# A change to a kernel

A Trainium2 kernel in raw Bass. Each change is traced through the code before it is run; then its result is given, and at the end why.

## The inputs

From the reference program:

~~~python
kernel_name = 'mk_decoder_preln_d2_seqx_r8_3070c4'
~~~

The reference program's inputs, by name, type and shape:

~~~text
x: float32 [4, 256, 256]
ctx_1024: float32 [4, 256, 128]
fside_BxSx2_0: float32 [4, 256, 2]
L0_attn_w_qkv: float32 [768, 256]
L0_attn_b_qkv: float32 [768]
L0_attn_w_out: float32 [256, 256]
L0_attn_b_out: float32 [256]
L0_xattn_Wq: float32 [128, 128]
L0_xattn_bq: float32 [128]
L0_xattn_Wk: float32 [128, 128]
L0_xattn_bk: float32 [128]
L0_ffn_weight1: bfloat16 [704, 256]
L0_ffn_weight2: bfloat16 [704, 256]
L0_ffn_weight3: bfloat16 [256, 704]
L1_attn_W_in: float32 [3080, 256]
L1_attn_conv_w: float32 [2560, 4]
L1_attn_conv_b: float32 [2560]
L1_attn_A: float32 [8]
L1_attn_D: float32 [8]
L1_attn_dt_bias: float32 [8]
L1_attn_norm_weight: float32 [512]
L1_attn_W_out: float32 [256, 512]
L1_xattn_Wq: float32 [256, 256]
L1_xattn_Wkv: float32 [128, 512]
L1_xattn_Wout: float32 [256, 256]
L1_xattn_bout: float32 [256]
L1_ffn_ln1_w: float32 [256]
L1_ffn_ln2_w: float32 [256]
L1_ffn_Wq: float32 [256, 4096]
L1_ffn_Wk: float32 [256, 512]
L1_ffn_Wv: float32 [256, 512]
L1_ffn_Wo: float32 [4096, 256]
L1_ffn_Wr: float32 [256, 32]
L1_ffn_expert_bias: float32 [32]
L1_ffn_Wg: float32 [32, 256, 128]
L1_ffn_Wu: float32 [32, 256, 128]
L1_ffn_Wd: float32 [32, 128, 256]
L1_ffn_Wsg: float32 [256, 128]
L1_ffn_Wsu: float32 [256, 128]
L1_ffn_Wsd: float32 [128, 256]
~~~

## The kernel

This version passes the check below. Parts that the changes do not touch are left out, as marked.

~~~python
from contextlib import ExitStack
import concourse.bass as bass
from concourse import mybir
F32 = mybir.dt.float32
BF16 = mybir.dt.bfloat16
F32R = mybir.dt.float32r
ALU = mybir.AluOpType
ACT = mybir.ActivationFunctionType
AX = mybir.AxisListType
P = 128
B = 4
S = 256
D = 256
T = B * S
# ... lines 15 to 17 left out
LN_EPS = 1e-5
# ... lines 19 to 29 left out
        self.ident = self.sb("ident", [P, P])
# ... lines 31 to 35 left out
        self.ps = ctx.enter_context(nc.psum_tensor("ps", [P, 8, BANK], F32))
    def sb(self, name, shape, dt=F32, ctx=None):
        return (ctx or self.ctx).enter_context(self.nc.sbuf_tensor(name, shape, dt))
    def sem(self, name):
        self.sems.append(self.nc.alloc_semaphore(name=name))
        return self.sems[-1]
# ... lines 42 to 45 left out
class Ahead:
    def __init__(self, core, name, src, kind="layer"):
        self.core, self.src, self.kind = core, src, kind
        self.s_stats, self.s_mv = core.sem(name + "_next_stats"), core.sem(name + "_next_moments")
        self.s_ve, self.s_rstd = core.sem(name + "_next_variances"), core.sem(name + "_next_rstds")
    def vector(self, e, b):
        core, a = self.core, slice(2 * b, 2 * b + 2)
        for t in (2 * b, 2 * b + 1):
            e.bn_stats(core.stats[:, t, :], self.src[:, t, :]).then_inc(self.s_stats, 1)
# ... lines 55 to 57 left out
    def gpsimd(self, e, b):
        core, a = self.core, slice(2 * b, 2 * b + 2)
        mean, var = core.mv[:, a, 0], core.mv[:, a, 1]
        n = 0
        def step(ins):
# ... lines 63 to 65 left out
            e.wait_ge(self.s_ve, {"layer": 1, "rms": 3, "both": 3}[self.kind] * b + n)
# ... lines 67 to 78 left out
class Norm:
    def __init__(self, core, name, ctx, banks, tiles_of=None):
        self.core, self.banks = core, banks
# ... lines 82 to 87 left out
        core = self.core
# ... lines 89 to 91 left out
    def tensor(self, e, pairs=range(NT // 2)):
        for pair in pairs:
# ... lines 94 to 102 left out
    def scalar(self, e):
        for pair in range(NT // 2):
            e.wait_ge(self.s_turned, pair + 1)
            bank = self.core.ps[:, self.banks[pair % 2], :].rearrange("p (k t) -> p k t", k=KD)
            e.activation(self.outT[:, :, pair * S:(pair + 1) * S], bank, ACT.Copy).then_inc(self.s_T, 1)
    def wait_T(self, e, pairs=NT // 2):
        e.wait_ge(self.s_T, pairs)
def small_head_attention(core, tag, nh, w, io, rope):
    nc, ps = core.nc, core.ps
# ... lines 112 to 116 left out
    HV = 32
# ... lines 118 to 125 left out
    S_BANK, T_BANK, AV_BANK, G_BANK, RING_BANK = 0, 2, 4, 5, 6
# ... lines 127 to 130 left out
    for at in range(FIRST, LAST):
# ... lines 132 to 147 left out
    with ExitStack() as ctx:
        sb = lambda n, s, dt=F32: core.sb(tag + n, s, dt, ctx)
        sem = lambda n: core.sem(tag + n)
# ... lines 151 to 154 left out
        wo = sb("wo", [P, KD, D])
# ... lines 156 to 171 left out
        s_wq, s_wk, s_wv, s_late = (sem(n) for n in ("wq_in", "wk_in", "wv_in", "late_in"))
# ... lines 173 to 188 left out
        s_gc, s_gt, s_rs, s_no = sem("group_copied"), sem("group_turned"), sem("inverse_sums"), sem("group_done")
# ... lines 190 to 203 left out
        src = (lambda k, a, b: ctxT[:, a:b]) if rope else (lambda k, a, b: normT[:, k, a:b])
# ... lines 205 to 226 left out
        def _(e):
            if not rope:
                x = io["x"].rearrange("(t p) d -> p t d", p=P)
                e.dma_start(core.x[:, 0:2, :], x[:, 0:2, :]).then_inc(s_x[0], 16)
                e.dma_start(core.ident[:], io["ident"]).then_inc(s_ident, 16)
# ... lines 232 to 235 left out
            else:
                for dst, name in ((bq, "bq"), (bk, "bk"), (bv, "bv")):
                    e.dma_start(dst[:], w[name].partition_broadcast(P)).then_inc(s_b, 16)
# ... lines 239 to 243 left out
            e.dma_start(bo[:], w["bo"].partition_broadcast(P)).then_inc(s_late, 16)
            e.dma_start(wo[:], w["o"].rearrange("(k p) o -> p k o", p=P)).then_inc(s_late, 16)
# ... lines 246 to 253 left out
        def _(e):
            if rope:
                e.tensor_copy(ident16[:], core.ident[:]).then_inc(s_id, 1)
# ... lines 257 to 265 left out
            if not rope:
                e.wait_ge(s_set, 1)
                for b in range(B):
                    pair = slice(2 * b, 2 * b + 2)
                    e.wait_ge(s_mv, 2 * b + 2)
                    e.tensor_scalar(ve[:, pair], mv[:, pair, 1], LN_EPS, None, ALU.add).then_inc(s_ve, 1)
                    e.wait_ge(s_ve, b + 1)
                    e.tensor_tensor(rstd[:, pair], ve[:, pair], core.minus_half[:, 0:2], ALU.pow).then_inc(s_rstd, 1)
                    if b == 0:
                        e.wait_ge(s_ident, 16)
                        e.tensor_copy(ident16[:], core.ident[:]).then_inc(s_id, 1)
# ... lines 277 to 284 left out
            for b in range(B):
# ... lines 286 to 293 left out
                if b == 0:
                    e.wait_ge(s_n, NT)
                    e.wait_ge(s_late, 32)
# ... lines 297 to 302 left out
        def _(e):
# ... lines 304 to 395 left out
            for at in range(FIRST, LAST):
# ... lines 397 to 405 left out
                for b in range(B):
# ... lines 407 to 430 left out
                    if at == shut(b) + 1:
                        e.wait_ge(s_late, 32)
# ... lines 433 to 437 left out
        def _(e):
# ... lines 439 to 445 left out
            def copy_group(u):
# ... lines 447 to 449 left out
                e.activation(attG[:, u % 2, :], ps[:, AV_BANK, 0:S], ACT.Copy).then_inc(s_gc, 1)
            def copy_maxima(c):
# ... lines 452 to 455 left out
                e.activation(nmaxT[:, c % 2, :], bank(r).bitcast(BF16)[0:4 * CU, 0:S], ACT.Copy).then_inc(s_mT, 1)
            def copy_turned(b, what, done):
                r = rounds[what, b]
                e.wait_ge(s_round, r + 1)
                e.activation(normT[:, :, b * S:(b + 1) * S], bank(r).rearrange("p (k t) -> p k t", k=KD),
                             ACT.Copy).then_inc(done, 1)
            def high(b, m):
# ... lines 463 to 465 left out
                e.activation(place(b, m, 0), heads(raw[:, m, :]), ACT.Copy).then_inc(s_hi[m], 1)
            def middle(b, m):
                e.wait_ge(s_rest[m], b + 1)
                e.activation(place(b, m, (3, 1)[m]), heads(rest[:, m, :]), ACT.Copy).then_inc(s_mid[m], 1)
            def copy_stack(b, c):
# ... lines 471 to 473 left out
                e.activation(stacks[0][0:HG * PITCH, 4 * c:4 * c + 4, b * S:(b + 1) * S], out[0:HG * PITCH],
                             ACT.Copy).then_inc(s_stk[0], 1)
# ... lines 476 to 504 left out
        def _(e):
# ... lines 506 to 528 left out
            def divide(u):
                b, g = u // UPB, u % UPB
                e.wait_ge(s_gt, u + 1)
                sums = ps[:, G_BANK, 0:S].rearrange("p (j h c) -> p j h c", j=2, c=HV)
                e.reciprocal(rsum[:, u % 2], sums[:, :, :, hd]).then_inc(s_rs, 1)
                e.wait_ge(s_rs, u + 1)
# ... lines 535 to 570 left out
            def take_values(b):
# ... lines 572 to 576 left out
                of = bank(r).rearrange("p (k h c) -> p k h c", k=2, c=hd)
                if rope:
                    e.tensor_copy(out, of).then_inc(s_vc, 1)
                else:
                    e.wait_ge(s_b, 48)
                    e.tensor_tensor(out, of, bv[:].rearrange("p (h c) -> p h c", c=hd)[:, None, :, :]
                                    .to_broadcast([P, 2, nh, hd]), ALU.add).then_inc(s_vc, 1)
# ... lines 584 to 653 left out
FF = 704
FT = (FF + P - 1) // P
NB = 64
NSB = 32
NG = D * FF // (NB * NSB)
# ... lines 659 to 666 left out
class Nf4:
    def __init__(self, core, ctx, dram, room):
        sb = lambda n, s, dt=BF16: core.sb("nf4_" + n, s, dt, ctx)
        self.core, self.dram = core, dram
        self.raw = sb("raw", [NG, 3, GW])
        self.turned = [sb("up0", [P, 4, 4 * NG]), sb("up1", [P, 4, 4 * NG]), sb("down", [P, 3, BANK])]
        self.scaled = [sb("scaled0", [P, 4, 4 * NG]), sb("scaled1", [P, 4, 4 * NG]), sb("scaled2", [P, 3, BANK])]
        self.spread = [sb("spread0", [P, 4, 4 * NG]), sb("spread1", [P, 4, 4 * NG]), sb("spread2", [P, 3, BANK])]
# ... lines 675 to 685 left out
        self.sums = sb("sums", [NG, 3], F32)
# ... lines 687 to 703 left out
        self.s_sum = core.sem("nf4_sums_ready")
# ... lines 705 to 713 left out
    def sync(self, e):
# ... lines 715 to 717 left out
        for m in range(3):
            e.dma_start(self.turned[m][:], self.dram[f"ffn_turned{m}"]).then_inc(self.s_turned, 16)
# ... lines 720 to 728 left out
    def gpsimd(self, e):
        e.memset(self.ones[:], 1.0).then_inc(self.s_ones, 1)
        e.tensor_copy(self.ident16[:], self.core.ident[:]).then_inc(self.s_ones, 1)
    def banks(self, m):
        return (4, 4, 3)[m], (4 * NG, 4 * NG, BANK)[m]
    def tensor_mean(self, e, mean_bank):
        ps = self.core.ps
        e.wait_ge(self.s_ones, 2)
        e.wait_ge(self.s_sum, 1)
        e.matmul(ps[0:NG, mean_bank, 0:3], self.ones[:], self.sums[:], start=True, stop=True)\
            .then_inc(self.s_mean, 1)
    def tensor(self, e, mean_bank, norm):
        ps, ident = self.core.ps, self.core.ident
# ... lines 742 to 746 left out
        def each(m, t):
            if m < 2:
                for i in range(16):
                    pick = self.pickU[:, i, :] if t == 0 else self.pickU16[:, t - 1, i, :]
                    yield pick, (self.turnedU if t == 0 else self.turnedU16)[:, m, :], i // 4, slice(i % 4 * NG, (i % 4 + 1) * NG)
            else:
                for f in range(FT):
                    pick = self.pickD[:, f, :] if t == 0 else self.pickD16[:, t - 1, f, :]
# ... lines 755 to 793 left out
    def scalar_copies(self, e, m, mean_bank):
        e.wait_ge(self.s_packT, 1 if m < 2 else 2)
        if m < 2:
            of = self.core.ps[0:96, mean_bank, 0:2 * NG].rearrange("p (m g) -> p m g", m=2)
            out = self.turnedU, self.turnedU16
        else:
            of = self.core.ps[0:33, 3, 0:D]
            out = self.turnedD, self.turnedD16
        for tile in out:
            e.activation(tile[:], of, ACT.Copy).then_inc(self.s_copied, 1)
    def scalar_spread(self, e, m):
        n, width = self.banks(m)
        e.wait_ge(self.s_spread, m + 1)
        e.activation(self.spread[m][:], self.core.ps[:, 0:n, 0:width], ACT.Copy).then_inc(self.s_spreadc, 1)
# ... lines 808 to 815 left out
    def vector_sums(self, e):
        e.tensor_reduce(self.sums[:], self.s1[:], AX.X, ALU.add).then_inc(self.s_sum, 1)
# ... lines 818 to 861 left out
def stage_cross_ffn_0(core, d):
    nc, ps = core.nc, core.ps
    with ExitStack() as ctx:
        sb = lambda n, s, dt=F32: core.sb("x0_" + n, s, dt, ctx)
        sem = lambda n: core.sem("x0_" + n)
# ... lines 867 to 878 left out
        sb = lambda n, s, dt=F32: core.sb("f0_" + n, s, dt, ctx)
        sem = lambda n: core.sem("f0_" + n)
# ... lines 881 to 898 left out
        def _(e):
            for dst, src in ((ctxT, "ctxT"), (wq, "x0_WqT"), (wk, "x0_WkT"), (bq, "x0_bq"), (bk, "x0_bk")):
                e.dma_start(dst[:], d[src]).then_inc(s_w, 16)
# ... lines 902 to 912 left out
        def _(e):
# ... lines 914 to 928 left out
            def turn(b):
# ... lines 930 to 933 left out
                for j in range(2):
                    for k in range(2):
                        mm = e.transpose(bank[:, k, j * P:(j + 1) * P],
                                         attn[:, b % 2, j * S + k * P:j * S + (k + 1) * P], core.ident[:])
# ... lines 938 to 988 left out
        def _(e):
# ... lines 990 to 1001 left out
            for m in range(2):
                e.wait_ge(nf4.s_w, m + 1)
                e.activation(upT[m][:].rearrange("p k f -> p (k f)"), nf4.back[m][:].rearrange("p c n -> p (c n)"),
                             ACT.Copy).then_inc(s_wc, 1)
# ... lines 1006 to 1009 left out
            e.activation(xH[:], norm1.outT[:], ACT.Copy).then_inc(s_xh, 1)
            e.wait_ge(nf4.s_w, 3)
            e.activation(downT[:].rearrange("p f n -> p (f n)"), nf4.back[2][:].rearrange("p c n -> p (c n)"),
                         ACT.Copy).then_inc(s_wc, 1)
            for i in range(2 * FT + 1):
# ... lines 1015 to 1020 left out
                if i >= 1:
                    half, f, n = (i - 1) // FT, (i - 1) % FT, size((i - 1) % FT)
                    e.wait_ge(s_h, i)
                    e.activation(hH[0:n, f, half * BANK:(half + 1) * BANK], h[0:n, (i - 1) % 2, :],
                                 ACT.Copy).then_inc(s_hh, 1)
# ... lines 1026 to 1093 left out
NHM = 8
HM = 64
DI = NHM * HM
NST = 128
CONV = DI + 2 * NHM * NST
CT = CONV // P
XT = DI // P
TAPS = 4
def stage_mamba_1(core, d):
    nc, ps = core.nc, core.ps
    ORDER = []
# ... lines 1105 to 1109 left out
    DT_AT, TURN_AT, RING, RR = 1, 8, 3, 3
    PAIRS = NHM // 2
    N = B * PAIRS
    SA, SB, CA, CB, Y, NORM, OUT = 0, 1, 2, 3, 4, 6, 7
    with ExitStack() as ctx:
        sb = lambda n, s, dt=F32: core.sb("m1_" + n, s, dt, ctx)
        sem = lambda n: core.sem("m1_" + n)
        mv, rstd, ahead = core.mv, core.rstd, Ahead(core, "m1", core.x)
        normed, lnT = sb("normed", [P, 4, D]), sb("ln_T", [P, KD, T])
        win = sb("win", [P, KD, DI + CONV + NHM])
        wo = sb("wo", [P, XT, D])
        conv_w, conv_b = sb("conv_w", [P, CT, TAPS]), sb("conv_b", [P, CT])
        bias_row, a_row = sb("bias_row", [P, NHM]), sb("a_row", [P, NHM])
        d_col, nw = sb("d_col", [P, XT]), sb("nw", [P, XT])
# ... lines 1124 to 1130 stand in the diff
        rest = sb("rest", [P, B, NHM])
        acc = sb("acc", [P, 2, T])
        xT, szT = sb("xT", [P, XT, T]), sb("szT", [P, XT, T])
        bT, cT = sb("bT", [P, NHM, T]), sb("cT", [P, NHM, T])
# ... lines 1135 to 1141 stand in the diff
        mixA = room[:, 1536:2560].rearrange("p (r j l) -> p r j l", r=2, j=2)
        mixB = room[:, 2560:3072].rearrange("p (r j l) -> p r j l", r=2, j=2)
        y = room[:, 3072:5120].rearrange("p (r q l) -> p r q l", r=2, q=PAIRS)
        yn = room[:, 5120:6144].rearrange("p (q l) -> p q l", q=PAIRS)
        sq = acc[:].rearrange("p r (q l) -> p r q l", q=PAIRS)
        s_small, s_wx, s_wb, s_wc, s_wz = (sem(n) for n in ("small_in", "w_x_in", "w_b_in", "w_c_in", "w_z_in"))
        s_const, s_late = sem("constants_in"), sem("late_in")
        s_set, s_round = sem("ident16_set"), sem("constants_rounded")
        s_n, s_tn, s_T = (sem("ln_" + n) for n in ("normed", "pair_turned", "pair_T"))
        s_pj, s_t3, s_cv, s_si, s_sz = (sem(n) for n in ("channels", "first_tap", "taps", "channels_silu", "z_silu"))
        s_dt, s_dtv, s_al = sem("dt_product"), sem("dt_step"), sem("a_low")
        s_xt, s_xd = sem("x_turned"), sem("x_scaled")
# ... lines 1154 to 1161 stand in the diff
        @block.sync
        def _(e):
            for src, dst in (("m1_A", a_row), ("m1_dt_bias", bias_row)):
                e.dma_start(dst[:], d[src].partition_broadcast(P)).then_inc(s_small, 16)
            e.dma_start(conv_w[:], d["m1_conv_w"]).then_inc(s_small, 16)
            e.dma_start(conv_b[:], d["m1_conv_b"]).then_inc(s_small, 16)
            e.dma_start(win[:, :, X0:B0], d["m1_winT"][:, :, X0:B0]).then_inc(s_wx, 16)
            e.dma_start(win[:, :, DT0:], d["m1_winT"][:, :, DT0:]).then_inc(s_wx, 16)
            e.dma_start(win[:, :, B0:C0], d["m1_winT"][:, :, B0:C0]).then_inc(s_wb, 16)
            e.dma_start(win[:, :, 0:X0], d["m1_winT"][:, :, 0:X0]).then_inc(s_wz, 16)
# ... lines 1172 to 1178 stand in the diff
            e.tensor_copy(ident16[:], core.ident[:]).then_inc(s_set, 1)
            e.wait_ge(s_dtv, 8)
            e.tensor_tensor(aL[:], a_dt[:], aH[:].bitcast(F32), ALU.subtract).then_inc(s_al, 1)
            e.wait_ge(s_const, 48)
            e.wait_ge(s_al, 1)
            for n in range(N + 4):
                b, q = n // PAIRS, n % PAIRS
                if n < N:
                    if n >= RR:
                        e.wait_ge(s_seg, n - RR + 1)
                    for part, a in enumerate((aH, aL)):
                        of = a[:, 2 * b:2 * b + 2, 2 * q:2 * q + 2, None].bitcast(F32)
                        ins = e.tensor_tensor(R[:, n % RR, part], tri[:, None, None, 0:P].to_broadcast([P, 2, 2, P]),
                                              of.to_broadcast([P, 2, 2, P]), ALU.mult)
                    ins.then_inc(s_R, 1)
                if n >= 8 and n % PAIRS == 0 or n == N + 3:
                    b = (n - 8) // PAIRS if n < N + 3 else B - 1
                    e.wait_ge(s_var, b + 1)
                    e.tensor_tensor(rs[:].rearrange("p t h -> p (t h)"), var[:].rearrange("p t h -> p (t h)"),
                                    core.minus_half[:, 0:2 * NHM], ALU.pow).then_inc(s_rs, 1)
# ... lines 1199 to 1201 left out
        def _(e):
            def turn(pair):
# ... lines 1204 to 1207 left out
                for j in range(2):
                    for k in range(KD):
                        mm = e.transpose(bank[:, k, j * P:(j + 1) * P], normed[:, 2 * (pair % 2) + j, k * P:(k + 1) * P],
                                         core.ident[:])
                mm.then_inc(s_tn, 1)
            def channels(i, half):
                kind, c = ORDER[i]
                at = (c if kind == "z" else XT + c) * P
                for k in range(KD):
                    mm = e.matmul(ps[:, 2 * (i % RING) + half, :], win[:, k, at:at + P],
                                  lnT[:, k, half * BANK:(half + 1) * BANK], start=(k == 0), stop=(k == KD - 1))
                return mm
            def turn_x(m):
# ... lines 1221 to 1223 left out
                for t in range(4):
                    at = (m % 2 * 4 + t) * P
                    mm = e.transpose(ps[:, 6, t * P:(t + 1) * P], xT[:, m // 2, at:at + P], core.ident[:])
# ... lines 1227 to 1229 left out
            for i, (kind, c) in enumerate(ORDER):
                if i >= RING:
                    was, of = ORDER[i - RING]
                    e.wait_ge(*((s_cv, 3 * (of + 1)) if was == "conv" else (s_sz, of + 1)))
                e.wait_ge(*((s_wz, 16) if kind == "z" else (s_wx, 32) if c < XT else (s_wb, 16) if c < XT + NHM else (s_wc, 16)))
# ... lines 1235 to 1242 left out
                if i == DT_AT:
                    for t in range(NT):
                        for k in range(KD):
                            mm = e.matmul(ps[:, 7, t * NHM:(t + 1) * NHM], lnT[:, k, t * P:(t + 1) * P], win[:, k, DT0:],
# ... lines 1247 to 1255 left out
            two = lambda a: a[:, None, :].to_broadcast([P, 2, P])
# ... lines 1257 to 1271 left out
            def products(n):
                b, q = n // PAIRS, n % PAIRS
                if b == 0:
                    e.wait_ge(s_si, XT + NHM + 2 * q + 2)
# ... lines 1276 to 1286 left out
            def outputs(n):
                b, q = n // PAIRS, n % PAIRS
# ... lines 1289 to 1291 left out
                place = lambda j, a: ps[HM * j:HM * (j + 1), Y + n % 2, a]
                of = lambda j, t: xdt[:, 2 * b + t, (2 * q + j) * HM:(2 * q + j + 1) * HM]
                for j in range(2):
                    e.matmul(place(j, slice(0, S)), of(j, 0), mixA[:, n % 2, j, :], start=True, stop=False)
                for j in range(2):
# ... lines 1297 to 1325 stand in the diff
                e.wait_ge(s_yn, PAIRS * (b + 1))
                for t in range(2):
                    for q in range(PAIRS):
                        mm = e.matmul(ps[:, OUT, t * D:(t + 1) * D], yn[:, q, t * P:(t + 1) * P], wo[:, q, :],
                                      start=(q == 0), stop=(q == PAIRS - 1))
# ... lines 1331 to 1333 left out
            e.wait_ge(s_cv, 3 * (CT - 2))
            for n in range(N + 8):
                if n < N:
                    growths(n)
# ... lines 1338 to 1356 stand in the diff
        @block.scalar
        def _(e):
            def silu(c):
                e.wait_ge(s_cv, 3 * (c + 1))
                out = xT[:, c, :] if c < XT else bT[:, c - XT, :] if c < XT + NHM else cT[:, c - XT - NHM, :]
                e.activation(out, acc[:, c % 2, :], ACT.Silu).then_inc(s_si, 1)
            for pair in range(NT // 2):
                e.wait_ge(s_tn, pair + 1)
                e.activation(lnT[:, :, pair * S:(pair + 1) * S], ps[:, 6 + pair % 2, :].rearrange("p (k t) -> p k t", k=KD),
                             ACT.Copy).then_inc(s_T, 1)
            e.wait_ge(s_small, 64)
            for i, (kind, c) in enumerate(ORDER):
# ... lines 1369 to 1387 left out
                if c == 7:
                    e.wait_ge(s_dtv, 7)
                    e.activation(aH[:], a_dt[:], ACT.Copy).then_inc(s_dtv, 1)
                if c == 9:
                    e.wait_ge(s_const, 48)
                    e.activation(afterR[:], after[:], ACT.Copy).then_inc(s_round, 1)
                    e.activation(ones[:], tri[:, P:2 * P], ACT.Copy).then_inc(s_round, 1)
                if c == 11:
                    e.wait_ge(s_rest, 1)
                    e.activation(rest[:].rearrange("p b h -> p (b h)"), ps[:, 7, 64:96], ACT.Copy).then_inc(s_restc, 1)
# ... lines 1398 to 1400 left out
            def exps(n):
                b, q, r = n // PAIRS, n % PAIRS, n % 2
# ... lines 1403 to 1408 left out
                                       bias=rest[:, b, 2 * q + j:2 * q + j + 1])
                ins.then_inc(s_grow, 1)
                e.activation(growB[:, r], ps[:, SB, 0:S].rearrange("p (j l) -> p j l", j=2), ACT.Exp).then_inc(s_grow, 1)
            def square(n):
                b, q = n // PAIRS, n % PAIRS
                e.wait_ge(s_y2, n + 1)
# ... lines 1415 to 1440 stand in the diff
                if t >= 4 and t % 2 == 0:
                    e.wait_ge(s_tn, t // 2 - 1)
                e.tensor_scalar(normed[:, t % 4, :], core.x[:, t, :], mv[:, t, 0:1], rstd[:, t:t + 1],
                                ALU.subtract, ALU.mult).then_inc(s_n, 1)
            e.wait_ge(s_small, 64)
            seqs = lambda a: a.rearrange("p (b t) -> p b t", b=B)
            def scale_x(m):
                e.wait_ge(s_xt, m + 1)
                c, t = m // 2, slice(m % 2 * 4, m % 2 * 4 + 4)
                of = dt[:].rearrange("p (t h) -> p t h", h=NHM)[:, t, 2 * c:2 * c + 2, None]
                heads = lambda a: a.rearrange("p t (j n) -> p t j n", j=2)
                e.tensor_tensor(heads(xdt[:, t, c * P:(c + 1) * P]),
                                heads(ps[:, 6, :].rearrange("p (t n) -> p t n", t=4)),
                                of.to_broadcast([P, 4, 2, HM]), ALU.mult).then_inc(s_xd, 1)
            for c in range(CT):
                i = AT["conv", c]
                sums = seqs(acc[:, c % 2, :])
                chan = seqs(ps[:, 2 * (i % RING):2 * (i % RING) + 2, :].rearrange("p a n -> p (a n)"))
                for back in range(1, TAPS):
# ... lines 1460 to 1463 left out
                    e.scalar_tensor_tensor(sums[:, :, back:S], chan[:, :, 0:S - back],
                                           conv_w[:, c, TAPS - 1 - back:TAPS - back], sums[:, :, back:S],
                                           ALU.mult, ALU.add).then_inc(s_cv, 1)
                if c == 2:
                    e.wait_ge(s_dt, 1)
                    e.tensor_tensor(raw[:].rearrange("p (t h) -> p t h", h=NHM),
                                    ps[:, 7, 0:NT * NHM].rearrange("p (t h) -> p t h", h=NHM),
                                    bias_row[:, None, :].to_broadcast([P, NT, NHM]), ALU.add).then_inc(s_dtv, 1)
# ... lines 1472 to 1474 left out
                if c == 6:
                    e.wait_ge(s_dtv, 5)
                    e.scalar_tensor_tensor(dt[:], raw[:], 0.0, log1p[:], ALU.max, ALU.add).then_inc(s_dtv, 1)
                    e.wait_ge(s_dtv, 6)
                    e.tensor_tensor(a_dt[:], dt[:].rearrange("p (t h) -> p t h", h=NHM),
# ... lines 1480 to 1486 stand in the diff
                if n >= 2:
                    e.wait_ge(s_y, n - 1)
                e.wait_ge(s_grow, 2 * n + 1)
                e.tensor_tensor(mixA[:, r].rearrange("p j l -> p (j l)"), growA[:, r].rearrange("p j l -> p (j l)"),
# ... lines 1491 to 1494 left out
            def gate(n):
                b, q = n // PAIRS, n % PAIRS
                a = slice(b * S, (b + 1) * S)
                e.wait_ge(s_y, n + 1)
                if b >= 2:
                    e.wait_ge(s_yn, PAIRS * (b - 2) + q + 1)
                    e.wait_ge(s_sq, n - 2 * PAIRS + 1)
                out = y[:, b % 2, q, :]
                e.scalar_tensor_tensor(out, xT[:, q, a], d_col[:, q:q + 1], ps[:, Y + n % 2, 0:S],
                                       ALU.mult, ALU.add).then_inc(s_y1, 1)
# ... lines 1505 to 1515 stand in the diff
                    if q % 2 == 0:
                        e.wait_ge(s_sp, 2 * b + q // 2 + 1)
                    if b >= 1 and q == 0:
                        e.wait_ge(s_o, b)
                    e.scalar_tensor_tensor(yn[:, q, :], y[:, b % 2, q, :], nw[:, q:q + 1],
                                           ps[:, NORM + q // 2, q % 2 * S:(q % 2 + 1) * S],
                                           ALU.mult, ALU.mult).then_inc(s_yn, 1)
# ... lines 1523 to 1528 left out
            for n in range(N + 8):
# ... lines 1530 to 1533 left out
                b = n // PAIRS - 1
                if 0 <= b < B and n % PAIRS == 2:
                    variances(b)
                if 0 <= b - 1 < B:
                    if n % PAIRS == 0:
                        normalise(b - 1)
                    if n % PAIRS == 2:
# ... lines 1541 to 1545 left out
def stage_attention_1(core, d):
    nc, ps, res = core.nc, core.ps, core.res
# ... lines 1548 to 1565 left out
    with ExitStack() as ctx:
        sb = lambda n, s, dt=F32: core.sb("a1_" + n, s, dt, ctx)
        sem = lambda n: core.sem("a1_" + n)
        ln1 = sb("ln1", [P, KD])
        mv, rstd1, rstd2, ahead = core.mv, core.rstd, core.rstd2, Ahead(core, "a1", res, "rms")
# ... lines 1571 to 1577 left out
        wo, woH = sb("wo", [P, 2, 2, D]), sb("wo_high", [P, 2, 2, D], F32R)
# ... lines 1579 to 1583 left out
        pick32, pick = sb("pick32", [P, 4, P]), sb("pick", [P, 4, P], F32R)
# ... lines 1585 to 1610 left out
        s_sum, s_inv, s_ih, s_is = sem("sums"), sem("inverses"), sem("inverses_high"), sem("inverses_split")
# ... lines 1612 to 1616 left out
        two = lambda a: a[:, None, :].to_broadcast([P, 2, P])
        @block.sync
        def _(e):
# ... lines 1620 to 1627 left out
            e.dma_start(pick32[:], d["pick"]).then_inc(s_pick, 16)
            e.dma_start(odd[:], d["odd"]).then_inc(s_pick, 16)
            e.dma_start(wo[:, 0], d["a1_wo"][:, 0:2, :]).then_inc(s_wo[0], 16)
            e.dma_start(wq[:, 1], d["a1_wq"][2:4].rearrange("h p k c -> p h k c")).then_inc(s_wq[1], 16)
            e.dma_start(wo[:, 1], d["a1_wo"][:, 2:4, :]).then_inc(s_wo[1], 16)
            for p in range(2, NP + 2):
# ... lines 1634 to 1638 left out
                if r >= 2:
                    e.wait_ge(s_out, B * (r - 1))
                    e.dma_start(wo[:, r % 2], d["a1_wo"][:, 2 * r:2 * r + 2, :]).then_inc(s_wo[r % 2], 16)
# ... lines 1642 to 1659 left out
        def wo_low(e, p):
            e.wait_ge(s_woh, p + 1)
            e.tensor_tensor(woL[:, p % 2], wo[:, p % 2], woH[:, p % 2].bitcast(F32), ALU.subtract).then_inc(s_wol, 1)
# ... lines 1663 to 1677 left out
        def _(e):
            e.tensor_copy(ident16[:], core.ident[:]).then_inc(s_set, 1)
# ... lines 1680 to 1704 left out
        def _(e):
            def three(out, pairs, first=True, last=True):
                terms = [(aH, bH, aL, bL) for aH, aL, bH, bL in pairs]
                n = 3 * len(terms)
                at = 0
                for aH, bH, aL, bL in terms:
                    for a, b in ((aH, bH), (aH, bL), (aL, bH)):
                        mm = e.matmul(out, a, b, start=first and at == 0, stop=last and at == n - 1,
                                      skip_group_check=not first)
                        at += 1
                return mm
            def turn(b):
# ... lines 1717 to 1720 left out
                for j in range(2):
                    for k in range(KD):
                        mm = e.transpose(bank[:, k, j * P:(j + 1) * P], normed[:, 2 * b % 4 + j, k * P:(k + 1) * P],
                                         core.ident[:])
# ... lines 1725 to 1801 left out
            def sums(m):
                e.wait_ge(s_ex, 4 * m + 4)
                e.wait_ge(s_max, min(2 * m + 3, N))
                if m >= 1:
                    e.wait_ge(s_inv, m)
                for k in range(2):
                    for c in range(4):
                        s, j = 2 * m + c // 2, c % 2
                        if k == 0:
                            mm = e.matmul(ps[32 * c:32 * c + 32, P1_SHORT, S:2 * S], ones[:],
                                          probT[:, s % 4, j * S:(j + 1) * S], start=True, stop=False)
                        else:
                            mm = e.matmul(ps[32 * c:32 * c + 32, P1_SHORT, S + P:2 * S], ones[:],
                                          probT[:, s % 4, 2 * S + j * P:2 * S + (j + 1) * P], start=False, stop=True)
                mm.then_inc(s_sum, 1)
            def spread(s):
                e.wait_ge(s_is, s // 2 + 1)
                if s >= 1:
                    e.wait_ge(s_over, s)
                for j in range(2):
                    mm = e.matmul(ps[:, SPREAD, j * S:(j + 1) * S], pick[:, s % 2 * 2 + j, :],
                                  invS[:, s // 2 % 2, :], start=True, stop=True)
                mm.then_inc(s_bc, 1)
# ... lines 1825 to 1835 left out
            def project(s):
# ... lines 1837 to 1841 left out
                for t in range(2):
                    at = lambda j: slice(j * S + t * P, j * S + (t + 1) * P)
# ... lines 1844 to 1883 left out
        def _(e):
            def const_high(n):
                w, wH, s = ((wk, wkH, s_wk), (wv, wvH, s_wv))[n]
                e.wait_ge(s, 16)
                e.activation(wH[:], w[:], ACT.Copy).then_inc(s_wch, 1)
            def wq_high(p):
                e.wait_ge(s_wq[p % 2], 16 * (p // 2 + 1))
                e.activation(wqH[:, p % 2], wq[:, p % 2], ACT.Copy).then_inc(s_wqh, 1)
            def wo_high(p):
                e.wait_ge(s_wo[p % 2], 16 * (p // 2 + 1))
                e.activation(woH[:, p % 2], wo[:, p % 2], ACT.Copy).then_inc(s_woh, 1)
# ... lines 1895 to 1900 left out
            def v_copy(t):
                e.wait_ge(s_v, t + 1)
                e.activation(v[:, t, :], ps[:, (P2_LONG, AV, SPREAD, OUT)[t % 4], :], ACT.Copy).then_inc(s_vc, 1)
            def high(i):
# ... lines 1905 to 1908 left out
                e.activation(high_part, raw[:, i % 2, :], ACT.Copy).then_inc(s_xh, 1)
# ... lines 1910 to 1922 left out
            def mask_first():
                e.activation(heads(ps[:, P1_LONG, :]), both(seed1[:]), ACT.Copy).then_inc(s_m1, 1)
            def mask_second(part):
                if part == 0:
                    e.activation(heads(ps[:, P2_LONG, :]), both(seed2[:]), ACT.Copy).then_inc(s_m2, 1)
                else:
                    e.activation(heads(ps[:, P2_SHORT, 0:S]), both(seed2[:, 0:P]), ACT.Copy).then_inc(s_m2, 1)
# ... lines 1930 to 1939 left out
            def inverse_high(m):
                e.wait_ge(s_inv, m + 1)
                e.activation(invH[:, m % 2, :], inv[:, m % 2, :], ACT.Copy).then_inc(s_ih, 1)
            def copy_spread(s):
# ... lines 1944 to 1946 left out
                e.activation(over[:, s % 2, :], ps[:, SPREAD, :], ACT.Copy).then_inc(s_over, 1)
            def o_high(s):
# ... lines 1949 to 1951 left out
                e.activation(oH[:, s % OR, :], o[:, s % 2, :], ACT.Copy).then_inc(s_oh, 1)
# ... lines 1953 to 1961 left out
            e.activation(pick[:], pick32[:], ACT.Copy).then_inc(s_pickr, 1)
# ... lines 1963 to 2005 left out
        def _(e):
# ... lines 2007 to 2045 left out
            def inverses(m):
                e.wait_ge(s_sum, m + 1)
# ... lines 2048 to 2104 left out
def stage_moe_1(core, d):
    nc, ps, res = core.nc, core.ps, core.res
    with ExitStack() as ctx:
        sb = lambda n, s, dt=F32: core.sb("e1_" + n, s, dt, ctx)
        sem = lambda n: core.sem("e1_" + n)
# ... lines 2110 to 2127 left out
        s_st, s_tw, s_wt, s_sp = sem("router_step"), sem("weights_turned"), sem("wT_ready"), sem("wT_stored")
# ... lines 2129 to 2136 left out
        s_pair, s_sum, s_out = sem("last_pair_done"), sem("last_pair_added"), sem("pair_out")
# ... lines 2138 to 2144 left out
        def _(e):
# ... lines 2146 to 2152 left out
            e.dma_start(d["token_weights"], wT[:]).then_inc(s_sp, 16)
            e.wait_ge(s_sp, 16)
# ... lines 2155 to 2165 left out
            for pair in range(NT // 2):
                e.wait_ge(s_sum, pair + 1)
# ... lines 2168 to 2197 left out
        def _(e):
            for pair in range(NT // 2):
# ... lines 2200 to 2202 left out
                for j in range(2):
                    for k in range(KD):
                        mm = e.transpose(bank_of(pair)[:, k, j * P:(j + 1) * P], normed[:, 2 * pair + j, k * P:(k + 1) * P],
                                         core.ident[:])
# ... lines 2207 to 2215 left out
            def turn_weights():
                e.wait_ge(s_st, ROUTER_STEPS)
                for half in range(2):
                    for t in range(4):
                        mm = e.transpose(ps[0:NE, 6 + half, t * P:(t + 1) * P], picked[:, 4 * half + t, :], core.ident[:])
# ... lines 2221 to 2274 left out
        def _(e):
            e.wait_ge(s_ln2, 16)
            for pair in range(NT // 2):
                if pair == 1:
                    e.wait_ge(s_we[0], 16)
                    e.activation(weH[:, 0, :], we[:, 0, :], ACT.Copy).then_inc(s_wh, 1)
                a = slice(pair * S, (pair + 1) * S)
                e.wait_ge(s_tn, pair + 1)
                for k in range(KD):
                    ins = e.activation(tT[:, k, a], bank_of(pair)[:, k, :], ACT.Copy, scale=ln2[:, k:k + 1])
                ins.then_inc(s_T, 1)
                e.wait_ge(s_T, pair + 1)
                e.activation(tH[:, :, a], tT[:, :, a], ACT.Copy).then_inc(s_th, 1)
# ... lines 2288 to 2295 left out
            def weights_high(i, s):
                e.wait_ge(s_we[s % SLOTS], i * 16 + (16 + 16 * (s // SLOTS)))
                e.activation(weH[:, s % SLOTS, :], we[:, s % SLOTS, :], ACT.Copy).then_inc(s_wh, 1)
            def act_high(i, s, half):
                e.wait_ge(s_act, i * (2 * SLOTS) + (2 * s + half + 1 + 1))
                e.activation(actH[:, s % 2, half * BANK:(half + 1) * BANK], act[:, half, :],
                             ACT.Copy).then_inc(s_ah, 1)
# ... lines 2303 to 2314 left out
        def _(e):
# ... lines 2316 to 2334 left out
            step(e.tensor_tensor(key[:], score[:], bias[:, None, :].to_broadcast([P, NT, NE]), ALU.add))
# ... lines 2336 to 2343 left out
            step(e.tensor_tensor(picked[:], picked[:], inv[:, :, None].to_broadcast([P, NT, NE]), ALU.mult))
# ... lines 2345 to 2379 left out
            for tp in range(NT // 2):
                e.wait_ge(s_pair, tp + 1)
                e.tensor_tensor(core.x[:, 2 * tp:2 * tp + 2, :], core.x[:, 2 * tp:2 * tp + 2, :],
                                ps[:, 4 + tp, :].rearrange("p (j n) -> p j n", j=2), ALU.add).then_inc(s_sum, 1)
ROUTER_STEPS = 1 + 2 * NT + 5
def stage_attention_0(core, d):
# ... lines 2386 to 2388 left out
    small_head_attention(core, "a0_", 16, w, {"kv_blocks": KD, "x": d["x"], "ident": d["ident"]}, rope=False)
# ... lines 2390 to 2397 left out
        core = Core(nc, ctx)
# ... lines 2399 to 2401 left out
def constants(np, bf16):
    p = np.arange(P)
    c = {"ident": np.eye(P, dtype=np.float32)}
    le = (p[:, None] <= p[None, :]).astype(np.float32)
    ones = np.ones((P, P), np.float32)
    c["tri"] = np.concatenate([le, ones], 1)
    c["after"] = (p[:, None] > p[None, :]).astype(np.float32)
    c["mask16_causal"] = np.where(p[:, None] < p[None, :], -1e9, 0.0).astype(bf16)
    later = np.where(p[:, None] < p[None, :], -1e9, 0.0).astype(bf16)
# ... lines 2411 to 2414 left out
    freq = ROPE_BASE ** (-(np.arange(half, dtype=np.float64) / half))
    angle = np.concatenate([freq, freq])[:, None] * np.arange(S)[None, :]
    sign = np.where(p < half, 1.0, -1.0)[:, None]
    cos, sin = np.cos(angle), np.sin(angle) * sign
    c["rot"] = np.stack([cos * P ** -0.5, sin * P ** -0.5, cos, sin], 1).astype(np.float32)
    block = np.arange(4)[None, :, None]
    c["pick"] = np.broadcast_to((p[:, None, None] // 32 == block) & (p[:, None, None] % 32 < 2), (P, 4, P)).astype(np.float32)
# ... lines 2422 to 2428 stand in the diff
    pickU = (row == 3 * block[None, None] + t).astype(np.float32) * np.array([1, 1, -1])[:, None, None, None]
    of = np.full(FT * P, -9)
    of[:FF] = hidden // NB
    pickD = (row[:33] == 3 * of.reshape(FT, P)[None, None] + t).astype(np.float32) * np.array([1, 1, -1])[:, None, None, None]
    c["nf4_pickU"], c["nf4_pickD"] = pickU[0].astype(np.float32), pickD[0].astype(np.float32)
    c["nf4_pickU16"] = np.ascontiguousarray(pickU[1:].transpose(1, 0, 2, 3)).astype(bf16)
    c["nf4_pickD16"] = np.ascontiguousarray(pickD[1:].transpose(1, 0, 2, 3)).astype(bf16)
    return c
def kernel(**inputs):
# ... lines 2438 to 2447 left out
    arrays = {
# ... lines 2449 to 2459 left out
        "m1_winT": by_rows(a["L1_attn_W_in"].T), "m1_woT": by_rows(a["L1_attn_W_out"].T),
        "m1_conv_w": by_rows(a["L1_attn_conv_w"]), "m1_conv_b": columns(a["L1_attn_conv_b"]),
        "m1_nw": columns(a["L1_attn_norm_weight"]), "m1_dt_bias": a["L1_attn_dt_bias"],
        "m1_A": a["L1_attn_A"], "m1_D": columns(np.repeat(a["L1_attn_D"], HM)),
# ... lines 2464 to 2472 left out
    for m in range(2):
        turned = by_hidden(a[f"L0_ffn_weight{m + 1}"]).T
        arrays[f"ffn_turned{m}"] = np.ascontiguousarray(turned.reshape(KD, P, FF).transpose(1, 0, 2)).reshape(P, 4, 4 * NG)
    turned = np.pad(by_hidden(a["L0_ffn_weight3"].T), ((0, FT * P - FF), (0, 0)))
    arrays["ffn_turned2"] = np.ascontiguousarray(turned.reshape(FT, P, D).transpose(1, 0, 2)).reshape(P, 3, BANK)
# ... lines 2478 to 2489 left out
~~~

## The check

Each version is built for the chip and then run in the instruction-level simulator with its race detector on. The run must end, and the outputs must be finite and agree with the reference within bounds. A version can fail by a data race, a semaphore race, a deadlock, NaN or inf, wrong values, a read of memory that it has not written, or a refusal by the build. The simulator fills memory that was never written with NaN and refuses most reads of bytes that still belong to an earlier tile. The race detector takes semaphore waits and drains, with what follows from them, as order. Queue order serves between TensorE's matmuls and transposes, except in the row-tile case below; on another engine it does not order a compute instruction's write after an earlier compute instruction's read, whatever the distance. It also counts as data races, when nothing orders them, two engines on one PSUM bank and 32-partition quadrant, reads included; two matmuls from different row tiles of one tiling mode into one bank and quadrant; and two Pool instructions in which different Q7 cores both read or both write the same 16 partitions, the cores being counted from each operand's start partition. A wait on an engine's compute instruction covers its earlier compute instructions. Most reads of SBUF or PSUM bytes last written under another tensor's name are refused, padding included.

## Change 1, to the kernel above

~~~diff
--- before.py
+++ after.py
@@ -1124,7 +1124,7 @@
         tri, after, ones = sb("tri", [P, 2 * P]), sb("after", [P, P]), sb("ones", [P, P], F32R)
         afterR = sb("after_r", [P, P], F32R)
         mask16, ident16 = sb("mask16", [P, P], BF16), sb("ident16", [P, P], BF16)
-        halves, pick = sb("halves", [P, 32]), sb("pick", [NHM, PAIRS, P])
+        halves = sb("halves", [P, 32])
         raw, dt, mag, log1p = (sb(n, [P, NT * NHM]) for n in ("dt_raw", "dt", "mag", "log1p"))
         a_dt = sb("a_dt", [P, NT, NHM])
         aH, aL = sb("a_high", [P, NT, NHM], F32R), sb("a_low", [P, NT, NHM], F32R)
@@ -1135,7 +1135,6 @@
         xdt = sb("xdt", [P, NT, DI])
         R = sb("rows", [P, RR, 2, 2, 2, P], F32R)
         var, rs = sb("var", [P, 2, NHM]), sb("rms", [P, 2, NHM])
-        turned, rsT = sb("sums", [P, S]), sb("rmsT", [NHM, S])
         room = win[:].rearrange("p k n -> p (k n)")
         growA = room[:, 0:1024].rearrange("p (r j l) -> p r j l", r=2, j=2)
         growB = room[:, 1024:1536].rearrange("p (r j l) -> p r j l", r=2, j=2)
@@ -1154,8 +1153,7 @@
         s_rest, s_restc = sem("rest_product"), sem("rest_copied")
         s_R, s_seg, s_grow, s_cb, s_mix = (sem(n) for n in ("rows_made", "growths", "exps", "cb", "mix"))
         s_y, s_y1, s_y2, s_sq = sem("y_summed"), sem("y_with_x"), sem("y_gated"), sem("squares")
-        s_sum, s_sumc, s_sumT, s_var, s_rs = (sem(n) for n in ("sums", "sums_copied", "sums_turned", "variances", "rms"))
-        s_rT, s_rTc, s_sp, s_yn = sem("rms_turned"), sem("rms_copied"), sem("rms_spread"), sem("y_normed")
+        s_sum, s_var, s_rs, s_sp, s_yn = (sem(n) for n in ("sums", "variances", "rms", "rms_spread", "y_normed"))
         s_o, s_x = sem("projected"), sem("x_added")
         block = ctx.enter_context(nc.Block())
         X0, B0, C0, DT0 = DI, 2 * DI, 2 * DI + NHM * P, DI + CONV
@@ -1172,7 +1170,7 @@
             e.dma_start(win[:, :, C0:DT0], d["m1_winT"][:, :, C0:DT0]).then_inc(s_wc, 16)
             for src, dst in (("tri", tri), ("after", after), ("mask16_causal", mask16)):
                 e.dma_start(dst[:], d[src]).then_inc(s_const, 16)
-            for src, dst in (("m1_halves", halves), ("m1_pick", pick), ("m1_D", d_col), ("m1_nw", nw), ("m1_woT", wo)):
+            for src, dst in (("m1_halves", halves), ("m1_D", d_col), ("m1_nw", nw), ("m1_woT", wo)):
                 e.dma_start(dst[:], d[src]).then_inc(s_late, 16)
         @block.gpsimd
         def _(e):
@@ -1297,29 +1295,25 @@
                     mm = e.matmul(place(j, slice(P, S)), of(j, 1), mixB[:, n % 2, j, :], start=False, stop=True)
                 mm.then_inc(s_y, 1)
             def sums(b):
-                e.wait_ge(s_sq, PAIRS * (b + 1))
                 if b >= 1:
                     e.wait_ge(s_yn, PAIRS * (b - 1) + 2)
                 for q in range(PAIRS):
-                    mm = e.matmul(ps[32 * q:32 * q + 32, NORM, 0:S], halves[:], sq[:, b % 2, q, :], start=True, stop=True)
+                    e.wait_ge(s_sq, PAIRS * b + q + 1)
+                    for t in range(2):
+                        mm = e.matmul(ps[:, NORM, t * NHM + 2 * q:t * NHM + 2 * q + 2], sq[:, b % 2, q, t * P:(t + 1) * P],
+                                      halves[:, 0:2], start=True, stop=True)
                 mm.then_inc(s_sum, 1)
-            def turn_sums(b):
-                e.wait_ge(s_sumc, b + 1)
-                for t in range(2):
-                    mm = e.transpose(ps[:, NORM, S + t * P:S + (t + 1) * P], turned[:, t * P:(t + 1) * P], core.ident[:])
-                mm.then_inc(s_sumT, 1)
-            def turn_rms(b):
+            def spread(b):
                 e.wait_ge(s_rs, b + 1)
-                for t in range(2):
-                    mm = e.transpose(ps[0:NHM, NORM, t * P:(t + 1) * P], rs[:, t, :], core.ident[:])
-                mm.then_inc(s_rT, 1)
-            def spread(b):
-                e.wait_ge(s_rTc, b + 1)
                 if b >= 1:
                     e.wait_ge(s_x, b)
                 for q in range(PAIRS):
-                    mm = e.matmul(ps[:, NORM + q // 2, q % 2 * S:(q % 2 + 1) * S], pick[:, q, :], rsT[:], start=True,
-                                  stop=True)
+                    for t in range(2):
+                        at = q % 2 * S + t * P
+                        for j in range(2):
+                            mm = e.matmul(ps[HM * j:HM * (j + 1), NORM + q // 2, at:at + P],
+                                          rs[:, t, 2 * q + j:2 * q + j + 1].to_broadcast([P, HM]), core.ident[:],
+                                          start=True, stop=True)
                     if q % 2:
                         mm.then_inc(s_sp, 1)
             def project(b):
@@ -1338,19 +1332,15 @@
                     products(n)
                 if n == 0:
                     e.wait_ge(s_xd, 2 * XT)
-                    e.wait_ge(s_late, 80)
+                    e.wait_ge(s_late, 64)
                     e.wait_ge(s_restc, 1)
                 if 1 <= n <= N:
                     outputs(n - 1)
                 b = n // PAIRS - 1
-                if 0 <= b < B:
-                    if n % PAIRS == 1:
-                        sums(b)
-                    if n % PAIRS == 2:
-                        turn_sums(b)
+                if 0 <= b < B and n % PAIRS == 1:
+                    sums(b)
                 if 0 <= b - 1 < B:
                     if n % PAIRS == 0:
-                        turn_rms(b - 1)
                         spread(b - 1)
                     if n % PAIRS == 1:
                         project(b - 1)
@@ -1415,26 +1405,11 @@
                 if b >= 2:
                     e.wait_ge(s_sum, b - 1)
                 e.activation(sq[:, b % 2, q, :], y[:, b % 2, q, :], ACT.Square).then_inc(s_sq, 1)
-            def copy_sums(b):
-                e.wait_ge(s_sum, b + 1)
-                if b >= 1:
-                    e.wait_ge(s_sumT, b)
-                e.activation(turned[:], ps[:, NORM, 0:S], ACT.Copy).then_inc(s_sumc, 1)
-            def copy_rms(b):
-                e.wait_ge(s_rT, b + 1)
-                if b >= 1:
-                    e.wait_ge(s_sp, 2 * b)
-                e.activation(rsT[:], ps[0:NHM, NORM, 0:S], ACT.Copy).then_inc(s_rTc, 1)
             for n in range(N + 8):
                 if n < N:
                     exps(n)
-                b = n // PAIRS - 1
-                if 0 <= b - 1 < B and n % PAIRS == 0:
-                    copy_rms(b - 1)
                 if 1 <= n <= N:
                     square(n - 1)
-                if 0 <= b < B and n % PAIRS == 1:
-                    copy_sums(b)
         @block.vector
         def _(e):
             for t in range(NT):
@@ -1480,7 +1455,7 @@
                                     a_row[:, None, :].to_broadcast([P, NT, NHM]), ALU.mult).then_inc(s_dtv, 1)
                 if TURN_AT <= c < TURN_AT + 2 * XT:
                     scale_x(c - TURN_AT)
-            e.wait_ge(s_late, 80)
+            e.wait_ge(s_late, 64)
             def mix(n):
                 r = n % 2
                 e.wait_ge(s_cb, n + 1)
@@ -1505,11 +1480,10 @@
                 e.wait_ge(s_y1, n + 1)
                 e.tensor_tensor(out, out, szT[:, q, a], ALU.mult).then_inc(s_y2, 1)
             def variances(b):
-                e.wait_ge(s_sumT, b + 1)
+                e.wait_ge(s_sum, b + 1)
                 if b >= 1:
                     e.wait_ge(s_rs, b)
-                of = ps[:, NORM, S:2 * S].rearrange("p (t q c) -> p t q c", t=2, q=PAIRS)[:, :, :, 0:2]
-                e.tensor_scalar(var[:].rearrange("p t (q j) -> p t q j", j=2), of, 1.0 / HM, LN_EPS,
+                e.tensor_scalar(var[:].rearrange("p t h -> p (t h)"), ps[:, NORM, 0:2 * NHM], 1.0 / HM, LN_EPS,
                                 ALU.mult, ALU.add).then_inc(s_var, 1)
             def normalise(b):
                 for q in range(PAIRS):
@@ -2422,7 +2396,6 @@
     c["odd"] = np.where(p % 32 == 1, -1.0, 0.0).astype(np.float32).reshape(P, 1)
     pair = np.arange(NHM // 2)[None, :, None]
     c["m1_halves"] = (p[:, None] // HM == np.arange(32)[None, :] % 2).astype(np.float32)
-    c["m1_pick"] = (np.arange(NHM)[:, None, None] == 2 * pair + p[None, None, :] // HM).astype(np.float32)
     hidden = np.arange(FF).reshape(NG, 8).T.reshape(-1)
     i, t, row = np.arange(16)[:, None], np.arange(3)[:, None, None, None], np.arange(96)[:, None, None]
     block = 4 * (i % 8) + 2 * (i // 8) + p[None, :] // 64
~~~

### Trace

1. Hunks in the diff's order.
- The SBUF tensors `pick`, `turned` and `rsT` go, while `halves` stays.
- The semaphores `s_sumc`, `s_sumT`, `s_rT` and `s_rTc` go; `s_sum, s_var, s_rs, s_sp, s_yn` stay.
- The sync block drops the `m1_pick` load on `s_late`.
- TensorE: `sums` swaps its operands and writes `ps[:, NORM, 0:16]`. `turn_sums` and `turn_rms` go. `spread` reads `rs` directly, with `core.ident` as moving operand. The `s_late` wait goes from 80 to 64.
- ScalarE: `copy_sums` and `copy_rms` go.
- VectorE: `s_late` becomes 64; `variances` waits on `s_sum` and reads columns 0:16.
- The constant `m1_pick` goes.

2. `s_late`: the loop now loads `m1_halves`, `m1_D`, `m1_nw` and `m1_woT`, four increments of 16, total 64. Both waits say 64, so each covers all four loads. SBUF use shrinks. The printed code holds no other use of the removed names within this stage; `pick` in attention_1 is its own tensor.

3. `sums` shapes. The stationary operand `sq[:, b % 2, q, t * P:(t + 1) * P]` is [128 channels, 128 tokens] and the moving operand `halves[:, 0:2]` is [128, 2]. The output is [128 tokens, 2]. `m1_halves` is `p // HM == col % 2`, so column 0 sums channels 0-63 and column 1 channels 64-127. Output columns are t*8+2q: 0, 8 for q=0, up to 6, 14 for q=3. All 16 columns on all 128 partitions are written. Both operands are F32.

4. Do the `start=True` matmuls in one bank damage each other? Each clears the written bits of bank 6, but the Trainium skill's PSUM page says bits, not data, are cleared. Every output is one matmul with start and stop, so nothing later accumulates on it. The values remain.

5. `variances` reads `ps[:, NORM, 0:2 * NHM]`, [128, 16], into `var` flattened as (t h). Column t*8+2q+j is head 2q+j, matching. VectorE has one PSUM input here and its output is in SBUF. The wait `s_sum >= b+1` covers the last matmul of `sums(b)` and the TensorE ones before it.

6. `spread` values. The stationary operand is `rs[:, t, 2q+j]` broadcast to [128, 64] with step 0; the moving operand is the 128x128 identity. Output[m, n] = sum over k of rs[k]·I[k, n] = rs[n], the inverse rms of token n for head 2q+j, on partitions 64j..64j+63. Column `at = q % 2 * S + t * P` gives 0, 128, 256, 384. `normalise` reads `NORM + q // 2`, columns `q % 2 * S` onward, 256 wide: the same place. Channel halves agree with `place(j, ...)` of `outputs`. For q=3, t=1, j=1 the output is bank 7, partitions 64-127, columns 384-511, in bounds. Step 0 is an ordinary element step of a free dimension, and the partition dimension stays 128 rows.

7. Do the half-width outputs clash? Both use K=128, starting at partition 0, so they are one row tile and two column tiles. The TensorE page states that matmuls complete in program order, and the row-tile exception is not met. `s_sp` is raised at q=1 on its last matmul, after all of bank 6, and at q=3 after all of bank 7.

8. Bank 6 between TensorE and VectorE. The b=0 trip: `sums(0)` at n=5. The earlier readers of bank 6 are `scale_x`, closed by `e.wait_ge(s_xd, 2 * XT)` at n=0. Then `variances(0)` reads after `s_sum >= 1`. The next TensorE write of bank 6 is `spread(0)` at n=8, after `s_rs >= 1`; Pool raises that after `s_var >= 1`, which is the completion of the VectorE read.
The b=1 trip: `sums(1)` at n=9 waits `s_yn >= 2`, after `normalise(0)` read q=0 and 1, the only pairs in bank 6. The b=3 trip: `sums(3)` at n=17 waits `s_yn >= 10`, which is pairs 0 and 1 of `normalise(2)`. The order holds on every trip.

9. Bank 7. `spread(b)` writes it after `s_x >= b`, and `project(b)` waits `s_yn >= 4(b+1)`, after all `normalise` reads. The accumulation in `project` is contiguous per t, and no `spread` falls inside it.

10. `rs` now has a later reader: can Pool overwrite it while `spread(b)` reads? Pool writes `rs` for b+1 after `s_var >= b+2`. That increment follows `s_sum >= b+2` on VectorE, from `sums(b+1)` at n=4b+9, behind `spread(b)` at n=4b+8 on TensorE. A wait on a TensorE instruction covers earlier ones, so the read is finished. For `var`, `s_rs >= b` covers Pool's read.

11. `sq`: each q waits `s_sq >= 4b+q+1`, exactly that square. The overwrite at b>=2 waits `s_sum >= b-1`, which is `sums(b-2)`. For n=8 that is `s_sum >= 1`; for n=15, `s_sum >= 2`. This is unaffected by the removed copies.

12. Deadlock by hand. `sums(0)` at n=5 needs four squares; the fourth needs `gate(3)`, which needs `outputs(3)` at TensorE n=4. VectorE n=6 needs `s_sum >= 1` from n=5. Pool n=8 makes R(8) before waiting `s_var >= 1`; TensorE n=8 needs R(8), then `s_rs >= 1`. For b=3: `sums` n=17, `variances` n=18, Pool n=19 (`n == N + 3`), `spread` n=20, `project` n=21, inside range 24. `spread(3)` needs `s_x >= 3`, raised from VectorE step 18 onward for b=2. No cycle appears.

13. Removed ScalarE waits: `s_sum`, `s_sumT`, `s_rT`, `s_sp`. They guarded `turned`, `rsT` and bank 6 reads that are gone too. `square` has its own `s_y2` and `s_sum` waits. The waits of `growths` and part of `exps` are left out; the printed lines show no reliance on the copies.

14. Weighing: layouts, counts and reuse close. The riskiest access is `spread` reading `rs` directly with a broadcast stationary operand; its reuse is closed by `e.wait_ge(s_sum, b + 1)` in `variances` through `s_var`. A small doubt remains on builder treatment of the step-0 weights and on the unprinted waits. The forecast is a pass.

Verdict before the run: it passes the check (chance of passing: 86 in 100).

### Result

The version passed the check. It also gave the right result on a Trainium2 chip.

## Why change 1 passed

A near version deadlocked:

~~~text
DeadlockException: Deadlock detected!
simulate(): machine quiescent with 21 timeline(s) still parked — deadlock:
  core 0 I-3281: parked on SemWait { wait: SyncWait { sync_type: semaphore, id: 129, ant_name: Some("m1_growths"), wait_mode: sem_ge_imm, wait_value: Some(10), wait_reg: None }, receive_overhead_ns: 35 }
  core 0 I-3750: parked on SemWait { wait: SyncWait { sync_type: semaphore, id: 141, ant_name: Some("m1_y_normed"), wait_mode: sem_ge_imm, wait_value: Some(2), wait_reg: None }, receive_overhead_ns: 12 }
[cut]
~~~

From that version to this one:

~~~diff
--- before.py
+++ after.py
@@ -1295,8 +1295,8 @@
                     mm = e.matmul(place(j, slice(P, S)), of(j, 1), mixB[:, n % 2, j, :], start=False, stop=True)
                 mm.then_inc(s_y, 1)
-            def sums(b, pairs):
-                if b >= 1 and pairs[0] == 0:
+            def sums(b):
+                if b >= 1:
                     e.wait_ge(s_yn, PAIRS * (b - 1) + 2)
-                for q in pairs:
+                for q in range(PAIRS):
                     e.wait_ge(s_sq, PAIRS * b + q + 1)
                     for t in range(2):
@@ -1338,8 +1338,6 @@
                     outputs(n - 1)
                 b = n // PAIRS - 1
-                if 0 <= b < B and n % PAIRS == 0:
-                    sums(b, (0, 1, 2))
                 if 0 <= b < B and n % PAIRS == 1:
-                    sums(b, (3,))
+                    sums(b)
                 if 0 <= b - 1 < B:
                     if n % PAIRS == 0:
@@ -1406,5 +1404,5 @@
                 e.wait_ge(s_y2, n + 1)
                 if b >= 2:
-                    e.wait_ge(s_sum, 2 * (b - 1))
+                    e.wait_ge(s_sum, b - 1)
                 e.activation(sq[:, b % 2, q, :], y[:, b % 2, q, :], ACT.Square).then_inc(s_sq, 1)
             for n in range(N + 8):
@@ -1483,5 +1481,5 @@
                 e.tensor_tensor(out, out, szT[:, q, a], ALU.mult).then_inc(s_y2, 1)
             def variances(b):
-                e.wait_ge(s_sum, 2 * b + 2)
+                e.wait_ge(s_sum, b + 1)
                 if b >= 1:
                     e.wait_ge(s_rs, b)
~~~

The easiest break was queue order on TensorE. For b >= 1, `sums(b)` waits `e.wait_ge(s_yn, PAIRS * (b - 1) + 2)`. Those increments come from `normalise(b - 1)` on VectorE, which waits `s_sp`, and `s_sp` is raised only by `spread(b - 1)`, on the same TensorE queue. `spread(b - 1)` must therefore be queued ahead of `sums(b)`.

The line that keeps this right is `if 0 <= b < B and n % PAIRS == 1:` before `sums(b)`. With PAIRS = 4, `spread(0)` stands at n = 8 and `sums(1)` at n = 9, so `s_yn` can reach 2.

The near version also called `sums(b, (0, 1, 2))` at `n % PAIRS == 0`, ahead of `spread(b - 1)` in the same trip. At n = 8 TensorE waits for `s_yn >= 2` with `spread(0)` behind it. The message names that wait: `m1_y_normed`, value 2, at I-3750. The `m1_growths` wait for 10 (I-3281) is likely Pool at n = 12, `s_seg >= n - RR + 1` = 10; the growth for n = 9 sits behind the parked TensorE queue.

The rule comes from the code: a wait cannot be met by work queued behind it on its own engine.

The trace in hindsight. The forecast was right. Step 8 supplied the deciding facts: `sums(1)` at n = 9 waits `s_yn >= 2`, and `spread(0)` is at n = 8. It used them only for the bank 6 race. Step 12 said "No cycle appears" without following `s_yn` back through `normalise(0)` and `s_sp` to `spread(0)`, the one loop that the near version closes. Recounted, step 8 names too few earlier readers of bank 6: ScalarE's copies into `lnT` also read `ps[:, 6 + pair % 2, :]`, which is bank 6 for even pairs. Steps 12 and 13 rest partly on left-out lines: the waits of `growths`, part of `exps`, and part of VectorE's loop. The result settles, for this build and for the chip run, the doubt in step 14 about step-0 weights in `spread`.

To carry over. When work moves earlier on an in-order engine queue, follow each of its waits back through the other engines, and check that nothing in the chain is queued on the same engine behind that wait.
